# A change to a kernel

A Trainium2 kernel in raw Bass. Each change is traced through the code before it is run; then its result is given, and at the end why.

## The inputs

The reference program's inputs, by name, type and shape:

~~~text
x: float32 [16, 64, 512]
ctx_4096: float32 [16, 64, 512]
pos_BxS2: int32 [16, 64]
mask_BxSxS2_ik0: int32 [16, 64, 64]
L0_xattn_Wq: float32 [64, 64]
L0_xattn_bq: float32 [64]
L0_xattn_Wk: float32 [64, 64]
L0_xattn_bk: float32 [64]
L0_xattn_Wv: float32 [64, 64]
L0_xattn_bv: float32 [64]
L0_xattn_Wo: float32 [64, 64]
L0_xattn_bo: float32 [64]
L0_ffn_gate_w: float32 [512, 8]
L0_ffn_expert_w: float32 [8, 512, 512]
L1_ffn_gate_w: float32 [512, 8]
L1_ffn_up_w: float32 [512, 1024]
L1_ffn_down_w: float32 [1024, 512]
L1_ffn_fc1_w: float32 [512, 256]
L1_ffn_fc2_w: float32 [256, 512]
L1_ffn_expert_w: float32 [256, 256]
L1_ffn_ln_gamma: float32 [512]
L1_ffn_ln_beta: float32 [512]
L2_xattn_Wq: float32 [512, 4096]
L2_xattn_Wk: float32 [512, 1024]
L2_xattn_Wv: float32 [512, 1024]
L2_xattn_Wo: float32 [4096, 512]
L2_ffn_weight: float32 [512, 512]
L2_ffn_bias: float32 [512]
L2_ffn_centroids: float32 [64, 512]
L2_ffn_assignments: int32 [512]
L3_xattn_Wq: float32 [512, 512]
L3_xattn_bq: float32 [512]
L3_xattn_Wk: float32 [512, 512]
L3_xattn_bk: float32 [512]
L3_xattn_Wv: float32 [512, 512]
L3_xattn_bv: float32 [512]
L3_xattn_interference: float32 [16, 4, 4]
L3_xattn_amp: float32 [1]
L3_xattn_Wo: float32 [512, 512]
L3_xattn_bo: float32 [512]
L3_ffn_c1_w: float32 [16, 512]
L3_ffn_c2_w: float32 [1792, 16]
L3_ffn_w1: float32 [1792, 512]
L3_ffn_w2t: float32 [1792, 512]
~~~

## The kernel

This version passes the check below. Parts that the changes do not touch are left out, as marked.

~~~python
from contextlib import ExitStack
import numpy as np
import concourse.bass as bass
from concourse import mybir
F32 = mybir.dt.float32
F32R = mybir.dt.float32r
I32 = mybir.dt.int32
U32 = mybir.dt.uint32
ALU = mybir.AluOpType
ACT = mybir.ActivationFunctionType
AX = mybir.AxisListType.X
P = 128
B, S, D = 16, 64, 512
NT = B * S // P
DC = D // P
N = B * S
HALF = N // 2
EPS = 1e-5
NEG = -1e9
H0, WIN = 8, 16
HD0 = S // H0
PADL = WIN // 2
KW = D + WIN - 1
# ... lines 24 to 30 left out
INTER, BLK, RANK = 1792, 32, 16
NI = INTER // P
def chunked(w):
    k, n = w.shape
    return np.ascontiguousarray(w.reshape(k // P, P, n).transpose(1, 0, 2).reshape(P, -1))
def constants():
    k = np.arange(P)
    parts = {
        "ident": np.eye(P),
# ... lines 40 to 53 left out
    for name, a in parts.items():
        at[name] = (cols, cols + a.shape[1])
        cols += a.shape[1]
# ... lines 57 to 63 left out
def lay_out(i):
# ... lines 65 to 71 left out
    def rows(v):
        return np.broadcast_to(v[None, :], (P, v.shape[0]))
    a = {"x": chunked(x), "c": chunked(c), "ct": chunked(c.T), "const": constants()[0]}
# ... lines 75 to 81 left out
    a["ln1"] = np.concatenate([rows(f["L1_ffn_ln_gamma"]), rows(f["L1_ffn_ln_beta"])], 1)
# ... lines 83 to 87 left out
    a["pos"] = rows(f["pos_BxS2"].reshape(-1))
# ... lines 89 to 91 left out
    a["ffn2"] = np.concatenate([chunked(f["L2_ffn_weight"].T), chunked(f["L2_ffn_centroids"].T),
                                rows(f["L2_ffn_bias"])], 1)
    a["assign"] = rows(f["L2_ffn_assignments"])
# ... lines 95 to 98 left out
    inter = np.broadcast_to(inter, (DC, 4, P // 16, M3, M3)).reshape(DC, P, M3).transpose(1, 0, 2).reshape(P, -1)
    a["small3"] = np.concatenate([f[f"L3_xattn_b{n}"].reshape(DC, P).T for n in "qkv"]
                                 + [inter, rows(f["L3_xattn_amp"]), rows(f["L3_xattn_bo"])], 1)
    c1, c2 = np.zeros((D, 3 * BLK), np.float32), np.zeros((3 * BLK, INTER), np.float32)
    for j in range(3):
        c1[:, j * BLK:j * BLK + RANK] = f["L3_ffn_c1_w"].T
        c2[j * BLK:j * BLK + RANK] = f["L3_ffn_c2_w"].T
    a["c1"], a["c2"] = chunked(c1), c2
    a["w1"] = chunked(f["L3_ffn_w1"].T)
    a["w2"] = chunked(f["L3_ffn_w2t"])
    return {n: np.ascontiguousarray(v) for n, v in a.items()}
X, XT, CT, C, CONST = 0, 4096, 8192, 12288, 16384
CONST_AT = constants()[1]
NCONST = (max(b for _, b in CONST_AT.values()) + 7) // 8 * 8
SMALL = CONST + NCONST
R = (SMALL + 1024 + 7) // 8 * 8
WORDS = 53200
# ... lines 116 to 122 stand in the diff
        self.sem, self.base, self.total = sem, base, total
    def __call__(self, n):
        assert n > 0
        return self.sem, self.base + n
class Machine:
    def __init__(self, nc, ctx, dram, out):
        self.nc, self.ctx, self.dram, self.out = nc, ctx, dram, out
        self.at = (nc.sbuf_base + 31) // 32 * 32
        self.A = self.buf("arena", 0, R)
        self.plain, self.split, self.words = None, None, 0
        self.bank = ctx.enter_context(nc.psum_tensor("banks", [P, 8, 512], F32))
        self.spare, self.fresh = [], 156
        self.vector_self, self.vector_own = self.sem("vector_self"), 0
        self.half_set, self.var_done, self.rstd_done, self.xn_done = (
            self.sem(n) for n in ("half_set", "var_done", "rstd_done", "xn_done"))
        self.turned, self.xt_done = self.sem("turned"), self.sem("xt_done")
    def sem(self, name, total=None):
        if self.fresh:
            self.fresh -= 1
            s = Sem(self.ctx.enter_context(self.nc.semaphore(name)), 0, total)
        else:
            old = self.spare.pop(0)
            s = Sem(old.sem, old.base + old.total, total)
        if total:
            self.spare.append(s)
        return s
# ... lines 149 to 155 left out
    def f(self, at, n, *shape):
        if at < R:
            t = self.A[:, at:at + n]
        elif at < R + self.words:
            t = self.plain[:, at - R:at - R + n]
        else:
            return self.r(at, n, *shape).bitcast(F32)
        return shaped(t, shape)
    def r(self, at, n, *shape):
        at -= R + self.words
        assert at >= 0
        return shaped(self.split[:, at:at + n], shape)
    def const(self, name):
        lo, hi = CONST_AT[name]
        return self.A[:, CONST + lo:CONST + hi]
    def load(self, sp, to, src, sem, part=P):
        sp.dma_start(self.f(to, src.shape[-1])[0:part, :], src).then_inc(sem.sem, 16)
    def own(self, v, ins):
        ins.then_inc(self.vector_self.sem, 1)
        self.vector_own += 1
        v.wait_ge(*self.vector_self(self.vector_own))
    def moments(self, v, norm, t):
        f = self.f
        self.own(v, v.bn_stats(f(STAT + 6 * t, 6), f(X + t * D, D)))
        ins = v.bn_aggr(f(MEAN + 2 * t, 2), f(STAT + 6 * t, 6))
        if t % 4 == 3:
            self.own(v, ins)
            var = f(MEAN + 2 * (t - 3), 8, 4, 2)[:, :, 1]
            v.tensor_scalar(f(RSTD + t - 3, 4), var, EPS, None, ALU.add).then_inc(self.var_done.sem, 1)
# ... lines 185 to 189 left out
    def rsqrt_half(self, g, norm, h):
        f = self.f
        g.wait_ge(*self.var_done(2 * norm + h + 1))
        g.tensor_tensor(f(RSTD + 4 * h, 4), f(RSTD + 4 * h, 4), f(HALVES, 4), ALU.pow).then_inc(self.rstd_done.sem, 1)
    def scale(self, v, norm, xn):
        f = self.f
        for t in range(NT):
            if t % 4 == 0:
                v.wait_ge(*self.rstd_done(2 * norm + t // 4 + 1))
            v.tensor_scalar(f(xn + t * D, D), f(X + t * D, D), f(MEAN + 2 * t, 1), f(RSTD + t, 1), ALU.subtract,
                            ALU.mult).then_inc(self.xn_done.sem, 1)
def mm(pe, dst, lhsT, rhs, k=0, n=1):
    return pe.matmul(dst, lhsT=lhsT, rhs=rhs, start=(k == 0), stop=(k == n - 1))
def mm3(pe, dst, lhsT, rhs, k, n):
    for x, (i, j) in enumerate(((0, 0), (0, 1), (1, 0))):
        s = pe.matmul(dst, lhsT=lhsT[i], rhs=rhs[j], start=(k == 0 and x == 0), stop=(k == n - 1 and x == 2))
    return s
def stay_busy(m, pe, b, n):
    for _ in range(n):
        mm(pe, m.bank[:, b, 0:256], m.const("ident"), m.A[:, CONST:CONST + 256])
def turn4(m, pe, b, src):
    for c in range(DC):
        s = pe.transpose(m.bank[:, b, c * P:(c + 1) * P], src[:, c * P:(c + 1) * P], m.const("ident"))
    return s
def spread(t, count, step, n):
    return bass.AP(t.tensor, t.offset, [list(t.ap[0]), [step, count], [1, n]])
def attn0(m):
    f, A, bank, dram = m.f, m.A, m.bank, m.dram
    m.use("window", 2 * NT * KW + (1 + WIN) * D, 2 * WIN * D)
    K0, V0 = R, R + NT * KW
# ... lines 220 to 244 stand in the diff
    for what, t in todo:
        if what == "k" and t < 5:
            place[what, t] = t
        elif what == "q" and t in Q_BANK:
            place[what, t] = Q_BANK[t]
        else:
            place[what, t], ring = 5 + ring % 3, ring + 1
    cuts = [slice(c * P, (c + 1) * P) for c in range(4)]
    scale0 = HD0 ** -0.5
    bias0 = f(W0 + 4 * P, 4)
    dots = f(DOTS, WIN * D, WIN, D)
    hi, lo = m.r(ATT, WIN * D, WIN, D), m.r(ATT + WIN * D, WIN * D, WIN, D)
    def over_w(at, cut):
        return f(at, D)[:, cut].unsqueeze(1).broadcast_to([P, WIN, P])
    def sync(sp):
        m.load(sp, W0, dram["w0"], w0_in)
        for h in range(2):
            m.load(sp, C + h * 2048, dram["c"][:, h * 2048:(h + 1) * 2048], c_in[h])
        for h in range(2):
            m.load(sp, X + h * 2048, dram["x"][:, h * 2048:(h + 1) * 2048], x_in[h])
        m.load(sp, CONST, dram["const"], const_in)
    def tensor(pe):
        pe.wait_ge(*w0_in(16))
        for n, (what, t) in enumerate(todo):
# ... lines 269 to 276 left out
            mm(pe, bank[:, b, :], f(W0 + "qkv".index(what) * P, P),
               f((XT if what == "q" else C) + t * D, D)).then_inc(proj_mm.sem, 1)
        pe.wait_ge(*const_in(16))
        pe.wait_ge(*proj_out(24))
        at = CONST + CONST_AT["selw"][0] + P - 16
        begun = set()
        for w in range(WIN):
            if w >= 3:
                pe.wait_ge(*max_done(w - 2))
            for t in TURN:
                if t in ON_G:
                    pe.wait_ge(*prod_g(w * 3 + ON_G.index(t) + 1))
                else:
                    pe.wait_ge(*prod_v(w * 3 + [t in ts for ts in ON_V].index(True) + 1))
                sel = A[:, at - 16 * (t % 2):at - 16 * (t % 2) + 32]
                second = (w, t // 2) in begun
                begun.add((w, t // 2))
                pe.matmul(bank[t // 2 * 32:t // 2 * 32 + 32, 5 + w % 3, :], lhsT=sel, rhs=f(PROD + t * D, D),
                          start=not second, stop=second).then_inc(dots_mm.sem, 1)
# ... lines 296 to 335 stand in the diff
                v.wait_ge(*m.rstd_done(t // 4 + 1))
            v.tensor_scalar(f(XT + t * D, D), f(X + t * D, D), f(MEAN + 2 * t, 1), f(RSTD + t, 1), ALU.subtract,
                            ALU.mult).then_inc(m.xn_done.sem, 1)
        def top(w):
            v.wait_ge(*dots_out(w + 1))
            if w:
                v.wait_ge(*max_done(w))
            else:
                v.wait_ge(*pads_set(5))
            v.tensor_tensor(f(TOP, D), bank[:, 5 + w % 3, :], f(TOP, D), ALU.max).then_inc(max_done.sem, 1)
        v.wait_ge(*x_in[0](16))
        for t in range(4):
            m.moments(v, 0, t)
        v.wait_ge(*x_in[1](16))
        m.moments(v, 0, 4)
        for t in range(4):
            scale(t)
        for t in range(5, NT):
            m.moments(v, 0, t)
        for t in range(4, NT):
            scale(t)
        v.wait_ge(*pads_set(4))
        for w in range(WIN):
            for i, ts in enumerate(ON_V):
                t, n = ts[0], len(ts)
                if w == 0:
                    v.wait_ge(*proj_out(todo.index(("q", ts[-1])) + 1))
                else:
                    v.wait_ge(*dots_mm(NT * (w - 1) + TURN.index(ts[-1]) + 1))
                step = ts[-1] - t
                v.tensor_tensor(spread(f(PROD + t * D, D), n, step * D, D), bank[:, Q_BANK[t]:Q_BANK[t] + n, :],
                                spread(f(K0 + t * KW + w, D), n, step * KW, D), ALU.mult).then_inc(prod_v.sem, 1)
                if i == 1 and w:
                    top(w - 1)
        top(WIN - 1)
# ... lines 371 to 417 stand in the diff
        for at in (K0, V0):
            kv = f(at, NT * KW, NT, KW)
            g.memset(kv[:, :, 0:PADL], 0.0).then_inc(pads_set.sem, 1)
            g.memset(kv[:, :, PADL + D:KW], 0.0).then_inc(pads_set.sem, 1)
        g.memset(f(TOP, D), -3e38).then_inc(pads_set.sem, 1)
        m.rsqrt(g, 0)
        g.wait_ge(*pads_set(4))
        for w in range(WIN):
            for t in ON_G:
                if w == 0:
                    g.wait_ge(*proj_out(todo.index(("q", t)) + 1))
                else:
# ... lines 430 to 455 stand in the diff
        act.wait_ge(*w0_in(16))
        for n, (what, t) in enumerate(todo):
            act.wait_ge(*proj_mm(n + 1))
            b = bank[:, place[what, t], :]
            if what == "q":
                to = b if t in Q_BANK else f(XT + t * D, D)
            else:
                to = f((K0 if what == "k" else V0) + t * KW + PADL, D)
            j = "qkv".index(what)
            act.activation(to, b, ACT.Identity, bias=bias0[:, j:j + 1]).then_inc(proj_out.sem, 1)
        for w in range(WIN):
            act.wait_ge(*dots_mm(NT * (w + 1)))
            act.activation(f(DOTS + w * D, D), bank[:, 5 + w % 3, :], ACT.Copy).then_inc(dots_out.sem, 1)
        act.activation(seltr[:, :], f(CONST + CONST_AT["selt"][0], NT * P), ACT.Copy).then_inc(selt_done.sem, 1)
        for c, cut in enumerate(cuts):
# ... lines 471 to 477 stand in the diff
def gate_rows(m, act, mm_sem, mm_at, out_sem, to):
    for h in range(2):
        act.wait_ge(*mm_sem(mm_at + h + 1))
        act.activation(m.f(to + h * HALF, HALF)[0:E0, :], m.bank[0:E0, 4 + h, :], ACT.Copy).then_inc(out_sem.sem, 1)
def gate_turn(m, pe, rows_done, turned, to):
    pe.wait_ge(*rows_done(2))
    for t in range(NT):
        s = pe.transpose(m.bank[:, 7, t * E0:(t + 1) * E0], m.f(to + t * P, P)[0:E0, :], m.const("ident")[0:E0, 0:E0])
    s.then_inc(turned.sem, 1)
def ffn0(m):
    f, r, A, bank, dram = m.f, m.r, m.A, m.bank, m.dram
    LOT = DC * D
    XN, WREP = R, R + 4096
    GATE = R + 4096 + 128
    LOG = GATE + 32
    TOP8, IDX, TMP = LOG + 64, LOG + 128, LOG + 192
# ... lines 494 to 501 left out
    ghi, glo, gate_mm, rows_done, gate_turned = (
        m.sem(f"ffn0_{n}", k) for n, k in (("ghi", 1), ("glo", 1), ("gate_mm", 2), ("rows", 2), ("gturned", 1)))
# ... lines 504 to 523 left out
    def tensor(pe):
# ... lines 525 to 538 left out
        for e in range(E0):
            pe.wait_ge(*elo(e + 1))
            for t in range(NT):
                if e:
                    pe.wait_ge(*x_done((e - 1) * NT + t + 1))
                elif t == 7:
# ... lines 545 to 548 left out
    def vector(v):
        v.wait_ge(*start)
        m.scale(v, 1, XN)
        for t in range(NT):
            v.wait_ge(*m.xt_done(t + 1))
            v.tensor_tensor(xs[1][:, :, t * P:(t + 1) * P], bank[:, t % 4, :].rearrange("p (c n) -> p c n", c=DC),
                            xs[0][:, :, t * P:(t + 1) * P].bitcast(F32), ALU.subtract).then_inc(xlo.sem, 1)
        v.wait_ge(*ghi(1))
        v.tensor_tensor(r(GS + 32, 32), f(GATE, 32), r(GS, 32).bitcast(F32), ALU.subtract).then_inc(glo.sem, 1)
# ... lines 558 to 566 left out
        v.tensor_tensor(f(TMP, NT), top[:, :, 1], top[:, :, 0], ALU.subtract).then_inc(gap_done.sem, 1)
        v.wait_ge(*frac_done(1))
        m.own(v, v.tensor_scalar(f(TMP + 8, NT), f(TMP, NT), 1.0, None, ALU.add))
        m.own(v, v.reciprocal(f(TMP + 8, NT), f(TMP + 8, NT)))
        m.own(v, v.tensor_tensor(f(TMP, NT), f(TMP, NT), f(TMP + 8, NT), ALU.mult))
# ... lines 572 to 574 left out
        for j, weight in ((0, TMP + 8), (1, TMP)):
            m.own(v, v.tensor_tensor(pick[j], m.const("iota8").unsqueeze(2).broadcast_to([P, E0, NT]),
                                     idx[:, :, j].unsqueeze(1).broadcast_to([P, E0, NT]), ALU.is_equal))
            m.own(v, v.tensor_tensor(pick[j], pick[j], f(weight, NT).unsqueeze(1).broadcast_to([P, E0, NT]), ALU.mult))
        v.tensor_tensor(f(WREP, 64, E0, NT), pick[0], pick[1], ALU.add).then_inc(wrep_done.sem, 1)
# ... lines 580 to 582 left out
        for e in range(E0):
            for t in range(NT):
                v.wait_ge(*expert_mm(e * NT + t + 1))
                x = f(X + t * D, D)
                v.scalar_tensor_tensor(x, bank[:, t, :], f(WREP + e * NT + t, 1), x, ALU.mult, ALU.add).then_inc(x_done.sem, 1)
                if e == E0 - 1:
                    v.wait_ge(*x_done(e * NT + t + 1))
                    m.moments(v, 2, t)
# ... lines 591 to 617 left out
    def pool(g):
        g.wait_ge(*start)
        for e in range(E0):
            g.wait_ge(*ehi(e + 1))
            g.tensor_tensor(r(EXS + e % 2 * 2 * LOT + LOT, LOT), f(STAGED + e % 3 * LOT, LOT),
                            r(EXS + e % 2 * 2 * LOT, LOT).bitcast(F32), ALU.subtract).then_inc(elo.sem, 1)
# ... lines 624 to 630 left out
GATEH, GATEL, LOG1, TOP1, RW1, NMAX1, KSUM1 = (W0 + x for x in (0, 32, 64, 128, 192, 200, 208))
def attn1(m):
    f, A, bank, dram = m.f, m.A, m.bank, m.dram
    KE, XN, KV, KET = R, R + 4096, R + 8192, R + 28672
# ... lines 635 to 637 left out
    ups = [m.buf(f"up1_{n}", at, DC * INT1, F32R) for n, at in (("hi", UPH), ("lo", UP))]
    downs = [m.buf(f"down1_{n}", at, NU1 * D, F32R) for n, at in (("hi", DOWNH), ("lo", DOWN))]
    mixs = [m.buf(f"latent1_{n}", at, DC * D, F32R) for n, at in (("hi", MH), ("lo", ML))]
    gates = [m.buf(f"gate1_{n}", at, DC * E0, F32R) for n, at in (("hi", GATEH), ("lo", GATEL))]
# ... lines 642 to 653 left out
    wide_mm, q_done, o_mm, x_done = (m.sem(f"attn1_{n}", NT) for n in ("wide_mm", "q", "o_mm", "x"))
# ... lines 655 to 660 left out
    def tensor(pe):
# ... lines 662 to 670 left out
        for t in range(NT):
# ... lines 672 to 675 left out
            for c in range(DC):
                s = mm(pe, bank[:, 2 + t % 2, 0:P], f(KET + c * N + t * P, P), f(CT + c * N + t * P, P), c, DC)
            s.then_inc(kv_mm.sem, 1)
        for t in range(NT):
            at = CONST + CONST_AT["selw"][0] + P - 16 - 16 * (t % 2)
            pe.wait_ge(*xe_done(t + 1))
            s = mm(pe, bank[t // 2 * 32:t // 2 * 32 + 32, 4, :], A[:, at:at + 32], f(XN + t * D, D), t % 2, 2)
        s.then_inc(sums_mm.sem, 1)
        pe.wait_ge(*lat_in(16))
        for j in range(NL):
            for k in range(NL):
                s = mm(pe, bank[:, 6 + j, :], f(EXT + k * LAT1 + j * P, P), f(FC2 + k * D, D), k, NL)
            s.then_inc(prod_mm.sem, 1)
        pe.wait_ge(*rsum_done(1))
        def widen(t):
# ... lines 691 to 693 left out
            mm(pe, bank[:, t % 2, :], A[:, at:at + P], f(KE, D)).then_inc(wide_mm.sem, 1)
        def mix(c, k):
            if k == 0 and c >= 2:
                pe.wait_ge(*mix_out(c - 1))
            s = mm(pe, bank[:, 5 - c % 2, :], f(FC1T + k * D + c * P, P), f(PROD1 + k * D, D), k, NL)
# ... lines 699 to 703 left out
        for t in range(NT):
# ... lines 705 to 709 left out
            mm(pe, bank[:, 6 + t % 2, :], f(KV + t * P, P), f(XN + t * D, D)).then_inc(o_mm.sem, 1)
            mix(t // NL, t % NL)
    def vector(v):
        v.wait_ge(*ke_done(NT))
        m.own(v, v.reciprocal(f(KSUM, NT), f(KSUM, NT)))
        v.wait_ge(*m.rstd_done(2 * 2 + 2))
        m.own(v, v.tensor_tensor(f(NBIAS, NT), f(MEAN, 2 * NT, NT, 2)[:, :, 0], f(RSTD, NT), ALU.mult))
        v.tensor_scalar(f(NBIAS, NT), f(NBIAS, NT), -1.0, None, ALU.mult).then_inc(nbias_done.sem, 1)
        for t in range(NT):
            v.wait_ge(*kv_mm(t + 1))
            v.scalar_tensor_tensor(f(KV + t * P, P), bank[:, 2 + t % 2, 0:P], f(KSUM + t, 1), m.const("block8"),
                                   ALU.mult, ALU.mult).then_inc(kv_done.sem, 1)
        v.wait_ge(*sums_mm(1))
        v.reciprocal(f(KE, D), bank[:, 4, :]).then_inc(rsum_done.sem, 1)
        def query(t):
            v.wait_ge(*wide_mm(t + 1))
            xq = f(XN + t * D, D)
            v.tensor_tensor(xq, xq, bank[:, t % 2, :], ALU.mult).then_inc(q_done.sem, 1)
        query(0)
        for t in range(NT):
# ... lines 730 to 732 left out
            x = f(X + t * D, D)
            v.tensor_tensor(x, bank[:, 6 + t % 2, :], x, ALU.add).then_inc(x_done.sem, 1)
            v.wait_ge(*x_done(t + 1))
            m.moments(v, 3, t)
    def scalar(act):
# ... lines 738 to 742 left out
        for t in range(NT):
            act.activation(f(XN + t * D, D), f(X + t * D, D), ACT.Exp, scale=f(RSTD + t, 1),
# ... lines 745 to 751 left out
        for hi, at, done in ((ups[0], UP, up_hi), (downs[0], DOWN, down_hi)):
            for k in range(4):
                act.activation(hi[:, k * 1024:(k + 1) * 1024], f(at + k * 1024, 1024), ACT.Copy).then_inc(done.sem, 1)
# ... lines 755 to 761 left out
    def pool(g):
        def low_of(pair, at, done, out, k):
            cut = slice(k * 1024, (k + 1) * 1024)
            g.wait_ge(*done(k + 1))
            g.tensor_tensor(pair[1][:, cut], f(at + k * 1024, 1024), pair[0][:, cut].bitcast(F32),
                            ALU.subtract).then_inc(out.sem, 1)
# ... lines 768 to 770 left out
        g.tensor_tensor(gates[1][:, :], f(GATE, DC * E0), gates[0][:, :].bitcast(F32), ALU.subtract).then_inc(gate_lo.sem, 1)
        for k in range(4):
            low_of(downs, DOWN, down_hi, down_lo, k)
        for c in range(DC):
            if c >= 2:
                m.rsqrt_half(g, 3, c - 2)
            cut = slice(c * D, (c + 1) * D)
            g.wait_ge(*mix_hi(c + 1))
            g.tensor_tensor(mixs[1][:, cut], f(MIXF + c % 2 * D, D), mixs[0][:, cut].bitcast(F32),
                            ALU.subtract).then_inc(mix_lo.sem, 1)
    m.end = x_done(NT)
    return tensor, vector, scalar, pool, sync
def ffn1(m):
    f, bank, dram = m.f, m.bank, m.dram
# ... lines 785 to 787 left out
    xs = [shaped(m.buf(f"x1_{n}", at, DC * N, F32R)[:, :], (DC, N)) for n, at in (("hi", XT), ("lo", R))]
# ... lines 789 to 792 left out
    gate_mm, rows_done, gate_turned, rw_done = (
        m.sem(f"ffn1_{n}", k) for n, k in (("gate_mm", 2), ("rows", 2), ("gturned", 1), ("rw", 1)))
# ... lines 795 to 887 left out
    def vector(v):
        v.wait_ge(*start)
        def scale(t):
# ... lines 891 to 894 left out
            v.tensor_scalar(f(XN + t % 4 * D, D), f(X + t * D, D), f(MEAN + 2 * t, 1), f(RSTD + t, 1), ALU.subtract,
                            ALU.mult).then_inc(m.xn_done.sem, 1)
        def x_low(t):
            v.wait_ge(*m.xt_done(8 + t + 1))
            v.tensor_tensor(xs[1][:, :, t * P:(t + 1) * P], bank[:, t % 4, :].rearrange("p (c n) -> p c n", c=DC),
                            xs[0][:, :, t * P:(t + 1) * P].bitcast(F32), ALU.subtract).then_inc(xlo.sem, 1)
# ... lines 901 to 907 left out
        def square(n):
            v.wait_ge(*relu_out(n + 1))
            sq = f(SQ[n % 2], HALF)
            v.tensor_tensor(sq, sq, bank[:, n % 4, :], ALU.mult).then_inc(sq_out.sem, 1)
# ... lines 912 to 918 left out
        v.tensor_tensor(f(RW, NT), top[:, :, 0], top[:, :, 1], ALU.add).then_inc(rw_done.sem, 1)
        for n in range(1, NU1):
            square(n)
        def total(t):
# ... lines 923 to 925 left out
            v.tensor_tensor(y, bank[:, t % 4, :], y, ALU.add).then_inc(ln_var.sem, 1)
# ... lines 927 to 929 left out
            v.tensor_scalar(f(RSTD + t, 1), f(MEAN + 2 * t + 1, 1), EPS, None, ALU.add).then_inc(ln_var.sem, 1)
        def normal(t):
            v.wait_ge(*ln_rstd(t + 1))
            v.tensor_scalar(y_of(t), y_of(t), f(MEAN + 2 * t, 1), f(RSTD + t, 1), ALU.subtract, ALU.mult).then_inc(ln_y.sem, 1)
        def final(t):
# ... lines 935 to 937 left out
            v.tensor_tensor(x, y_of(t), x, ALU.add).then_inc(x_done.sem, 1)
            v.wait_ge(*x_done(t + 1))
            m.moments(v, 4, t)
        def positions():
# ... lines 942 to 947 left out
            v.tensor_tensor(ropes[1][:, :], f(ROPE, 1024), ropes[0][:, :].bitcast(F32), ALU.subtract).then_inc(rope_lo.sem, 1)
# ... lines 949 to 1009 left out
    def pool(g):
        def h_low(n):
            g.wait_ge(*h_hi(n + 1))
            g.tensor_tensor(hs[1][:, n % NU1, :], f(SQ[n % 2], HALF), hs[0][:, n % NU1, :].bitcast(F32),
                            ALU.subtract).then_inc(h_lo.sem, 1)
        def beta(t):
            x = f(X + t * D, D)
            g.tensor_tensor(x, x, f(BETA, D), ALU.add).then_inc(beta_done.sem, 1)
        def rstd(t):
            g.wait_ge(*ln_var(2 * t + 2))
            g.tensor_tensor(f(RSTD + t, 1), f(RSTD + t, 1), f(HALVES, 1), ALU.pow).then_inc(ln_rstd.sem, 1)
        def gamma(t):
            y = y_of(t)
            g.wait_ge(*ln_y(t + 1))
            g.tensor_tensor(y, y, f(LN1, D), ALU.mult).then_inc(ln_g.sem, 1)
# ... lines 1025 to 1056 left out
def attn2(m):
    f, r, bank, dram, nc = m.f, m.r, m.bank, m.dram, m.nc
    STG_Q, STG_O, STG_KV = R, R + 2048, R + 4096
    QT, SC = XT, C + 2048
# ... lines 1061 to 1063 left out
    KT = CONST + CONST_AT["selt"][0]
# ... lines 1065 to 1068 left out
    LQ, LA = DC * QH2 * D2, QH2 * HALF
# ... lines 1070 to 1084 left out
    score_read, sub_done, exp_done, sum_done, att_done, turn_out = (
        m.sem(f"attn2_{n}") for n in ("score_read", "sub", "exp", "sum", "att", "turn_out"))
# ... lines 1087 to 1098 left out
    def group_load(sp, g, lo, hi, to, sem):
        sp.dma_start(f(to, hi - lo), dram["attn2"][g, :, lo:hi]).then_inc(sem.sem, 16)
# ... lines 1101 to 1116 left out
    def tensor(pe):
# ... lines 1118 to 1136 left out
        def k_rows(g, h):
            to = take(("k", g, h, 0))
# ... lines 1139 to 1141 left out
        def q_rows(g, q, h, between=None, pieces=False):
            to = take(("q", g, q, h))
# ... lines 1144 to 1152 left out
        def v_rows(g, h):
            to = take(("v", g, h, 0))
# ... lines 1155 to 1166 left out
        def turn(g, h):
            for k in range(2):
                pe.wait_ge(*att_done(2 * g + h + 1))
# ... lines 1170 to 1177 left out
        def apply(g, h):
            for k in range(2):
                pe.wait_ge(*bank_a(2 * g + h + 1))
                pe.wait_ge(*turn_out(2 * (2 * g + h) + k + 1))
                pair = [take(("a", g, h, 2 * k + b2)) for b2 in range(2)]
                for bp in (2 * k, 2 * k + 1):
                    for b2, to in enumerate(pair):
                        rows = slice(b2 * 64, b2 * 64 + 64)
# ... lines 1186 to 1189 left out
        def output(g, t, h):
            vector_has(pe, ("a", g, h, 1 if t < 2 else 3))
            to = take(("o", g, t, h))
# ... lines 1193 to 1253 left out
    def vector(v):
        v.wait_ge(*start)
        m.scale(v, 4, C)
        for t in range(NT):
            v.wait_ge(*m.xt_done(16 + t + 1))
            v.tensor_tensor(xs[1][:, :, t * P:(t + 1) * P], bank[:, 4 + t % 4, :].rearrange("p (c n) -> p c n", c=DC),
                            xs[0][:, :, t * P:(t + 1) * P].bitcast(F32), ALU.subtract).then_inc(xlo.sem, 1)
            if t == 3:
                v.wait_ge(*wq_hi(1))
                v.tensor_tensor(wqs[1], f(STG_Q, LQ), wqs[0].bitcast(F32), ALU.subtract).then_inc(wq_lo0.sem, 1)
        v.wait_ge(*rope_out(4))
        def rotary_cos(u):
            i, h = at_turn[u], u[2] if u[0] == "k" else u[3]
            v.wait_ge(*rot_copied(i + 1))
            v.tensor_tensor(f(QC + i % 2 * HALF, HALF), bank[:, place(u), :], COS[:, h * HALF:(h + 1) * HALF],
                            ALU.mult).then_inc(bank_v.sem, 1)
        def rotary_add(u):
            i, h = at_turn[u], u[2] if u[0] == "k" else u[3]
            rot, qc = f(ROT + i % 2 * HALF, HALF), f(QC + i % 2 * HALF, HALF)
            if u[0] == "k":
                to = f(KT + h * HALF, HALF)
            else:
                to = f(QT + h * QH2 * HALF, QH2 * HALF, 8, QH2, S)[:, :, u[2], :]
# ... lines 1277 to 1279 left out
            v.tensor_tensor(to, qc, rot, ALU.add).then_inc(rot_add.sem, 1)
# ... lines 1281 to 1283 left out
        def softmax_top(g, h):
# ... lines 1285 to 1287 left out
            rows, top = f(sc, 1024, 16, 64), f(SOFT + 32 * h, 16)
            v.wait_ge(*score_mm(2 * g + h + 1))
            v.tensor_tensor(s4, bank[:, 4:6, :].rearrange("p a (b h k) -> p (a b) h k", b=2, h=2), mk,
                            ALU.mult).then_inc(score_read.sem, 1)
# ... lines 1292 to 1294 left out
            v.tensor_tensor(rows, rows, top.unsqueeze(2).broadcast_to([P, 16, 64]), ALU.subtract).then_inc(sub_done.sem, 1)
        def softmax_sum(g, h):
            rows, tot = f(SC + h * 1024, 1024, 16, 64), f(SOFT + 32 * h + 16, 16)
            v.wait_ge(*exp_done(2 * g + h + 1))
            m.own(v, v.tensor_reduce(tot, rows, axis=AX, op=ALU.add))
            v.reciprocal(tot, tot).then_inc(sum_done.sem, 1)
        def apply_low(g, h, pieces=range(4)):
            for j in pieces:
                u = ("a", g, h, j)
                k, b2 = j // 2, j % 2
                lo, hi = (x[:, :, 2 * k * P:(2 * k + 2) * P].rearrange("p h (b c q) -> p b h c q", b=2, c=2)[:, :, :, b2, :]
                          for x in (ats[1], ats[0]))
                v.wait_ge(*at_hi(8 * g + 4 * h + j + 1))
                v.tensor_tensor(lo, bank[:, place(u), :].rearrange("p (b h q) -> p b h q", b=2, h=QH2),
                                hi.bitcast(F32), ALU.subtract).then_inc(bank_v.sem, 1)
        def output_add(g, t, h):
# ... lines 1311 to 1313 left out
            v.tensor_tensor(x, bank[:, place(u), :], x, ALU.add).then_inc(bank_v.sem, 1)
# ... lines 1315 to 1319 left out
        for g in range(G2):
            nxt = g + 1 < G2
            v.wait_ge(*wo_hi(g + 1))
            v.tensor_tensor(wos[1], f(STG_O, LQ), wos[0].bitcast(F32), ALU.subtract).then_inc(wo_lo.sem, 1)
# ... lines 1324 to 1354 left out
    def scalar(act):
# ... lines 1356 to 1358 left out
        for j, to in ((0, COS), (1, SIN)):
            for h in range(2):
                act.wait_ge(*rope_mm(2 * j + h + 1))
                act.activation(to[:, h * HALF:(h + 1) * HALF], bank[:, 4 + 2 * j + h, :], ACT.Copy).then_inc(rope_out.sem, 1)
# ... lines 1363 to 1375 left out
        def exps(g, h):
            rows = f(SC + h * 1024, 1024)
            act.wait_ge(*sub_done(2 * g + h + 1))
            act.activation(rows, rows, ACT.Exp, scale=scale2).then_inc(exp_done.sem, 1)
# ... lines 1380 to 1387 left out
        def apply_high(g, h):
            for j in range(4):
                u = "a", g, h, j
                k, b2 = j // 2, j % 2
                hi = ats[0][:, :, 2 * k * P:(2 * k + 2) * P].rearrange("p h (b c q) -> p b h c q", b=2, c=2)[:, :, :, b2, :]
# ... lines 1393 to 1429 left out
    def pool(g_):
        def rotary(u):
# ... lines 1432 to 1434 left out
            g_.tensor_tensor(rot, rot, SIN[:, h * HALF:(h + 1) * HALF], ALU.mult).then_inc(rot_sin.sem, 1)
        def divide(g, h):
            rows, tot = f(SC + h * 1024, 1024, 16, 64), f(SOFT + 32 * h + 16, 16)
            g_.wait_ge(*sum_done(2 * g + h + 1))
            g_.tensor_tensor(rows, rows, tot.unsqueeze(2).broadcast_to([P, 16, 64]), ALU.mult).then_inc(att_done.sem, 1)
# ... lines 1440 to 1442 left out
        for g in range(G2):
# ... lines 1444 to 1449 left out
            if nxt:
                g_.wait_ge(*wq_hi(g + 2))
                for lo in (0, LQ // 2):
                    cut = slice(lo, lo + LQ // 2)
                    g_.tensor_tensor(wqs[1][:, cut], f(STG_Q, LQ)[:, cut], wqs[0][:, cut].bitcast(F32),
                                     ALU.subtract).then_inc(wq_lo.sem, 1)
# ... lines 1456 to 1467 left out
MIX, SI, BVB = R + 11296, R + 8736, R + 6144
def ffn2(m):
    f, bank, dram = m.f, m.bank, m.dram
    WT, CENT, XN = R + 12288, C + 2048, R + 19456
# ... lines 1472 to 1476 left out
    ahot_done, dots_mm, sub_done, exp_done = (
        m.sem(f"ffn2_{n}") for n in ("ahot", "dots_mm", "sub", "exp"))
# ... lines 1479 to 1491 left out
    def tensor(pe):
# ... lines 1493 to 1521 left out
        mm(pe, bank[:, 5, :], f(QSEL + 32, P)[0:NCL, :], f(AHOT, D)[0:NCL, :]).then_inc(rsel_mm.sem, 1)
        for t in range(3, NT):
            dense(t)
    def vector(v):
# ... lines 1526 to 1533 left out
        v.tensor_scalar(f(AHOT, D), f(ASG, D), m.const("posid")[:, 0:1], None, ALU.is_equal).then_inc(ahot_done.sem, 1)
# ... lines 1535 to 1541 left out
            v.tensor_tensor(mix, mix, m.const("ident"), ALU.add)
# ... lines 1543 to 1548 left out
        m.own(v, v.tensor_reduce(top8, b7, axis=AX, op=ALU.max))
        v.tensor_tensor(dt, b7, wide8, ALU.subtract).then_inc(sub_done.sem, 1)
        v.wait_ge(*exp_done(1))
        m.own(v, v.tensor_reduce(top8, dt, axis=AX, op=ALU.add))
# ... lines 1553 to 1556 left out
        m.own(v, v.tensor_reduce(top8, dt, axis=AX, op=ALU.max))
        v.wait_ge(*count_mm(1))
        m.own(v, v.tensor_scalar(f(QSEL + 16, 1)[0:NCL, :], bank[0:NCL, 6, 0:1], 0.0, None, ALU.is_gt))
        v.tensor_scalar(f(QSEL + 32, P)[0:NCL, :], f(ONES, P)[0:NCL, :], f(QSEL + 16, 1)[0:NCL, :], None,
                        ALU.mult).then_inc(csel_done.sem, 1)
        def with_bias(t):
# ... lines 1563 to 1565 left out
            v.tensor_tensor(f(YS[t % 2], D), bank[:, t % 4, :], f(CENT + DC * NCL, D), ALU.add).then_inc(y_done.sem, 1)
        with_bias(0)
        for t in range(NT):
# ... lines 1569 to 1572 left out
            v.scalar_tensor_tensor(x, f(YS[t % 2], D), f(QSEL + t, 1), x, ALU.mult, ALU.add).then_inc(x_done.sem, 1)
            v.wait_ge(*x_done(t + 1))
            m.moments(v, 6, t)
    def scalar(act):
# ... lines 1577 to 1581 left out
        act.wait_ge(*sub_done(1))
        act.activation(f(DT, 512), f(DT, 512), ACT.Exp, scale=10.0).then_inc(exp_done.sem, 1)
        act.wait_ge(*rsel_mm(1))
        act.activation(f(RSEL, D), bank[:, 5, :], ACT.Copy).then_inc(rsel_done.sem, 1)
    def pool(g):
        m.rsqrt(g, 5)
        g.wait_ge(*rsel_done(1))
        for t in range(NT):
            y = f(YS[t % 2], D)
            g.wait_ge(*y_done(t + 1))
            g.tensor_tensor(y, y, f(RSEL, D), ALU.mult).then_inc(sel_done.sem, 1)
# ... lines 1593 to 1597 left out
def attn3(m):
    f, A, bank, dram = m.f, m.A, m.bank, m.dram
    BQK, BKM, BVS = R + 8760, R + 8768, R + 6656
    FW = {"k": R + 24576, "q": R + 26624, "v": R + 28672}
    KX, QT, VN, OT, XN = R + 12288, R + 16384, C, R + 20480, R + 20480
# ... lines 1603 to 1613 left out
    zero_set, vx_done, score_mm, score_read, exp_done = (
# ... lines 1615 to 1638 left out
    def tensor(pe):
# ... lines 1640 to 1644 left out
        for i, w in enumerate("vkq"):
            for c in range(DC):
# ... lines 1647 to 1649 left out
                for T in range(DC):
                    to, mix = bank[:, 4 + n % 4, T * P:(T + 1) * P], f(MIX + T * P, P)
                    if w == "v":
                        to, mix = to.rearrange("p (h m d) -> p h m d", h=4, m=M3), by_state(MIX + T * P)
# ... lines 1654 to 1692 left out
        def score(j):
# ... lines 1694 to 1700 left out
            for p in range(2):
                for b2 in range(2):
                    b = 4 * u + 2 * p + b2
                    for h in range(4):
                        rows = slice(32 * h, 32 * h + 32)
# ... lines 1706 to 1708 left out
        def turn(j, h):
            pe.wait_ge(*exp_done(j + 1))
# ... lines 1711 to 1770 left out
    def vector(v):
# ... lines 1772 to 1774 left out
        v.tensor_tensor(f(BKM, 16, DC, M3), f(BQK + 4, DC).unsqueeze(2).broadcast_to([P, DC, M3]),
                        m.const("is_m").unsqueeze(1).broadcast_to([P, DC, M3]), ALU.mult).then_inc(mask_bias.sem, 1)
        for t in range(NT):
            v.wait_ge(*vn_mm(t + 1))
            v.tensor_tensor(f(VN + t * D, D), bank[:, t, :], f(BVS, D), ALU.add).then_inc(vn_out.sem, 1)
        def top(j):
# ... lines 1781 to 1788 left out
            v.tensor_tensor(pr, scores, top.unsqueeze(2).broadcast_to([P, 32, S]), ALU.subtract).then_inc(score_read.sem, 1)
        def divide(j):
            T, u = j // UN, j % UN
            v.wait_ge(*o_mm(j + 1))
            v.reciprocal(f(INV, 256), bank[:, 6, 256:512]).then_inc(inv_done.sem, 1)
            v.wait_ge(*inv_done(j + 1))
            v.tensor_tensor(f(OT + T * N + u * 256, 256), bank[:, 6, 0:256], f(INV, 256), ALU.mult).then_inc(ot_done.sem, 1)
# ... lines 1796 to 1803 left out
    def scalar(act):
# ... lines 1805 to 1827 left out
        def exps(j):
            pr = f(PR[j], 2048)
            act.wait_ge(*score_read(j + 1))
            act.activation(pr, pr, ACT.Exp, scale=scale3).then_inc(exp_done.sem, 1)
# ... lines 1832 to 1862 left out
    def pool(g):
        g.memset(f(ONE, 64), 0.0).then_inc(zero_set.sem, 1)
        for t in range(NT):
            x = f(X + t * D, D)
            g.wait_ge(*m.xn_done(40 + t + 1))
            g.tensor_tensor(x, x, f(SM3 + 29, D), ALU.add).then_inc(bo_done.sem, 1)
# ... lines 1869 to 1893 left out
def ffn3(m):
    f, bank, dram = m.f, m.bank, m.dram
# ... lines 1896 to 1904 left out
    low, lowh = m.buf("low_stacked", XN, N, F32R), m.buf("low_high", XN + 1024, N, F32R)
# ... lines 1906 to 1913 left out
    hturned, ht_hi, ht_lo, out_mm, x_done = (m.sem(f"ffn3_{n}") for n in ("hturned", "ht_hi", "ht_lo", "out_mm", "x"))
    units = [(t, j, min(D, INTER - j * D)) for t in range(NT) for j in range(4)]
    NU = len(units)
    def sync(sp):
# ... lines 1918 to 1920 left out
        for t in range(NT):
            sp.wait_ge(*x_done(t + 1))
            sp.dma_start(m.out[t * P:(t + 1) * P, :], f(X + t * D, D)).then_inc(stored.sem, 16)
        sp.wait_ge(*stored(16 * NT))
    def tensor(pe):
# ... lines 1926 to 1946 left out
        def inter(u):
# ... lines 1948 to 1950 left out
            mm(pe, bank[:, u % 2, 0:wd], low[0:96, t * P:(t + 1) * P], c2s[0:96, j * D:j * D + wd]).then_inc(inter_mm.sem, 1)
# ... lines 1952 to 1959 left out
        def out(w):
# ... lines 1961 to 1971 left out
            s.then_inc(out_mm.sem, 1)
# ... lines 1973 to 2007 left out
    def vector(v):
        v.wait_ge(*c1_hi(1))
        v.tensor_tensor(c1s[1][:, :], f(C1S, DC * 96), c1s[0][:, :].bitcast(F32), ALU.subtract).then_inc(c1_lo.sem, 1)
        def add_wo(t):
# ... lines 2012 to 2014 left out
            v.tensor_tensor(x, bank[:, t % 4, :], x, ALU.add).then_inc(wo_add.sem, 1)
            v.wait_ge(*wo_add(t + 1))
            m.moments(v, 7, t)
        def scale(t):
            if t % 4 == 0:
                v.wait_ge(*m.rstd_done(2 * 7 + t // 4 + 1))
            v.tensor_scalar(f(XNS[t], D), f(X + t * D, D), f(MEAN + 2 * t, 1), f(RSTD + t, 1), ALU.subtract,
                            ALU.mult).then_inc(m.xn_done.sem, 1)
        def x_low(t):
            v.wait_ge(*m.xt_done(40 + t + 1))
            v.tensor_tensor(xs[1][:, :, t * P:(t + 1) * P], bank[:, 4 + t % 4, :].rearrange("p (c n) -> p c n", c=DC),
                            xs[0][:, :, t * P:(t + 1) * P].bitcast(F32), ALU.subtract).then_inc(xlo.sem, 1)
# ... lines 2027 to 2037 left out
        v.tensor_tensor(c2s[32:64, :], f(C2, INTER)[32:64, :], c2h[32:64, :].bitcast(F32),
                        ALU.subtract).then_inc(c2_lo.sem, 1)
        for t in range(4, NT):
            scale(t)
        def low_part(h):
            v.wait_ge(*low_hi(h + 1))
            v.tensor_tensor(low[64:96, h * HALF:(h + 1) * HALF], bank[64:96, 7 * h, :],
                            lowh[64:96, h * HALF:(h + 1) * HALF].bitcast(F32), ALU.subtract).then_inc(low_lo.sem, 1)
        def pick(u):
# ... lines 2047 to 2050 left out
            rows = bank[:, u % 2, 0:wd].rearrange("p (n k) -> p n k", k=BLK)
            v.wait_ge(*inter_mm(u + 1))
            m.own(v, v.tensor_reduce(tops, rows, axis=AX, op=ALU.max))
            v.tensor_tensor(blocks, rows, tops.unsqueeze(2).broadcast_to([P, nb, BLK]), ALU.is_equal).then_inc(inter_read.sem, 1)
        def mask(w):
# ... lines 2056 to 2066 left out
            v.scalar_tensor_tensor(f(HS + w % 2 * D, wd), bank[:, 2 + w % 2, 0:wd], 0.0, eq,
                                   ALU.max, ALU.mult).then_inc(h_read.sem, 1)
        def h_low(w):
            wd = units[w][2]
            cut = slice(w % 2 * D, w % 2 * D + wd)
            v.wait_ge(*ht_hi(w + 1))
            if w >= 2:
                v.wait_ge(*out_mm(w - 1))
            v.tensor_tensor(hts[1][:, cut], bank[:, 4 + w % 2, 0:wd], hts[0][:, cut].bitcast(F32),
                            ALU.subtract).then_inc(ht_lo.sem, 1)
# ... lines 2077 to 2096 left out
    def scalar(act):
# ... lines 2098 to 2108 left out
        def w2_high(j):
            lo, hi = j * 4 * D, min(K2, (j + 1) * 4 * D)
# ... lines 2111 to 2114 left out
        for rows in (slice(0, 32), slice(64, 96)):
# ... lines 2116 to 2125 left out
        def low_high(h):
            act.wait_ge(*low_mm(h + 1))
            cut = slice(h * HALF, (h + 1) * HALF)
# ... lines 2129 to 2133 left out
        for w in range(NU):
            wd = units[w][2]
            cut = slice(w % 2 * D, w % 2 * D + wd)
# ... lines 2137 to 2142 left out
    def pool(g):
# ... lines 2144 to 2147 left out
        def w2_low(k):
            lo, hi = k * D, (k + 1) * D
# ... lines 2150 to 2194 left out
~~~

## The check

Each version is built for the chip and then run in the instruction-level simulator with its race detector on. The run must end, and the outputs must be finite and agree with the reference within bounds. A version can fail by a data race, a semaphore race, a deadlock, NaN or inf, wrong values, a read of memory that it has not written, or a refusal by the build. The simulator fills memory that was never written with NaN and refuses most reads of bytes that still belong to an earlier tile.

## Change 1, to the kernel above

~~~diff
--- before.py
+++ after.py
@@ -116,7 +116,7 @@
 STAT, MEAN, RSTD, HALVES, NBIAS, W0 = SMALL, SMALL + 48, SMALL + 64, SMALL + 72, SMALL + 80, SMALL + 96
 SOFT = SMALL + 960
 def shaped(t, shape):
-    names = "abcd"[:len(shape)]
+    names = "abc"[:len(shape)]
     return t.rearrange(f"p ({' '.join(names)}) -> p {' '.join(names)}", **dict(zip(names, shape))) if shape else t
 class Sem:
     def __init__(self, sem, base=0, total=None):
@@ -220,25 +220,27 @@
     TOP, PROD = V0 + NT * KW, CT
     DOTS = TOP + D
     ATT = DOTS + WIN * D
-    SUM, MOM = PROD + 2048, W0 + 520
-    SLOTS = [K0 + 1024 * i for i in range(4)] + [XT + 1024 * i for i in range(4)]
-    CUT = D // 2
+    SLOTS, SUM = [DOTS + j * 2 * D for j in range(8)] + [K0 + j * 2 * D for j in range(4)], PROD + 2048
+    sizes = (4, 2, 2, 4, 2, 2)
+    groups = [(p * WIN + sum(sizes[:i]), n) for p in range(4) for i, n in enumerate(sizes)]
+    sums = [(first, pair) for first, size in groups for pair in (((0, 1), (2, 3), (0, 2)) if size == 4 else ((0, 1),))]
+    summed = {first + pair[1]: n for n, (first, pair) in enumerate(sums)}
+    last_sum = {first: n for n, (first, pair) in enumerate(sums)}
     seltr = m.buf("selt_split", CT, NT * P, F32R)
     w0_in, const_in = m.sem("w0_in", 16), m.sem("const_in", 16)
     x_in, c_in = [m.sem(f"x_in{h}", 16) for h in range(2)], [m.sem(f"c_in{h}", 16) for h in range(2)]
     pads_set, proj_mm, proj_out = (m.sem(n, k) for n, k in (("pads_set", 5), ("proj_mm", 24), ("proj_out", 24)))
     prod_v, prod_g, dots_mm, dots_out, max_done = (
         m.sem(n, k) for n, k in (("prod_v", 48), ("prod_g", 48), ("dots_mm", 128), ("dots_out", 16), ("max", 16)))
-    sub_done, exp_done, sum_mm, sum_done, hi_done = (
-        m.sem(n, 4) for n in ("sub", "exp0", "sum_mm", "sum_done", "att_hi"))
-    att_v, att_g, low_v, low_g = (m.sem(n, 2) for n in ("att_v", "att_g", "att_low_v", "att_low_g"))
+    sub_done, exp_done, sum_mm, sum_done, att_done, hi_done, low_done = (
+        m.sem(n, 4) for n in ("sub", "exp0", "sum_mm", "sum_done", "att", "att_hi", "att_low"))
     selt_done, wide_mm, av_done, pair_done, out_mm = (
-        m.sem(n, k) for n, k in (("selt_done", 1), ("wide_mm", 64), ("av_done", 64), ("pair_done", 32), ("out0_mm", 32)))
+        m.sem(n, k) for n, k in (("selt_done", 1), ("wide_mm", 64), ("av_done", 64), ("pair_done", len(sums)), ("out0_mm", len(groups))))
     add_done = m.sem("add0_done", NT)
     ON_V, ON_G = ((0, 2), (4, 6), (7,)), (1, 3, 5)
     Q_BANK = {0: 0, 2: 1, 4: 2, 6: 3, 7: 4}
     TURN = (0, 2, 1, 4, 6, 3, 7, 5)
-    SUM_BANK = (0, 1, 6, 7)
+    PAIRS = ((0, 2), (1, 3), (4, 6), (5, 7))
     todo = ([("k", t) for t in range(NT)] + [("v", t) for t in range(4)] + [("q", t) for t in range(NT)]
             + [("v", t) for t in range(4, NT)])
     place, ring = {}, 0
@@ -296,40 +298,37 @@
         for c, cut in enumerate(cuts):
             pe.wait_ge(*exp_done(c + 1))
             for w in range(WIN):
-                s = mm(pe, bank[:, SUM_BANK[c], 0:P], m.const("ident"), dots[:, w, cut], w, WIN)
+                s = mm(pe, bank[:, c, 0:P], m.const("ident"), dots[:, w, cut], w, WIN)
             s.then_inc(sum_mm.sem, 1)
-        stay_busy(m, pe, 4, 10)
+        stay_busy(m, pe, 7, 22)
         pe.wait_ge(*selt_done(1))
-        pe.wait_ge(*sum_done(2))
-        pe.wait_ge(*low_v(2))
+        pe.wait_ge(*low_done(4))
         def to_out(k):
-            p = k // 8
-            pe.wait_ge(*pair_done(k + 1))
-            if k == 8:
-                pe.wait_ge(*sum_done(4))
-            if k % 8 == 0 and p >= 2:
+            first, size = groups[k]
+            p, i = k // len(sizes), k % len(sizes)
+            pe.wait_ge(*pair_done(last_sum[first] + 1))
+            if i == 0 and p >= 2:
                 pe.wait_ge(*add_done(2 * (p - 1)))
-            for i in range(2):
-                s = mm(pe, bank[:, 4 + p % 2 * 2 + i, :], f(W0 + 3 * P, P), f(SLOTS[2 * k % 8] + i * D, D), k % 8, 8)
+            for x in range(2):
+                s = mm(pe, bank[:, 4 + p % 2 * 2 + x, :], f(W0 + 3 * P, P), f(SLOTS[first % 12] + x * D, D), i, len(sizes))
             s.then_inc(out_mm.sem, 1)
+        due = [first + size - 1 + (6 if size == 4 else 4) for first, size in groups]
         for n in range(4 * WIN):
-            half, q, w = n // (2 * WIN), n // WIN % 2, n % WIN
+            p, w = n // WIN, n % WIN
             if n >= 2:
                 pe.wait_ge(*av_done(n - 1))
-            if n == 2 * WIN:
-                pe.wait_ge(*low_g(2))
-            for i in range(2):
-                for x, part in enumerate((hi, lo)):
-                    for j in range(2):
-                        t = 4 * q + 2 * j + i
-                        rows = slice(t // 2 * 32, t // 2 * 32 + 32)
-                        s = pe.matmul(bank[:, n % 2 * 2 + j, i * CUT:(i + 1) * CUT], lhsT=seltr[rows, t * P:(t + 1) * P],
-                                      rhs=part[rows, w, half * CUT:(half + 1) * CUT], start=x == 0, stop=x == 1)
+            for x, part in enumerate((hi, lo)):
+                for i, t in enumerate(PAIRS[p]):
+                    rows = slice(t // 2 * 32, t // 2 * 32 + 32)
+                    s = pe.matmul(bank[:, n % 2 * 2 + i, :], lhsT=seltr[rows, t * P:(t + 1) * P], rhs=part[rows, w, :],
+                                  start=x == 0, stop=x == 1)
             s.then_inc(wide_mm.sem, 1)
-            if n % 2 and n >= 5:
-                to_out((n - 5) // 2)
-        to_out(30)
-        to_out(31)
+            for k in range(len(groups)):
+                if due[k] == n:
+                    to_out(k)
+        for k in range(len(groups)):
+            if due[k] >= 4 * WIN:
+                to_out(k)
     def vector(v):
         def scale(t):
             if t % 4 == 0:
@@ -371,47 +370,40 @@
         v.wait_ge(*max_done(WIN))
         for cut in cuts:
             v.tensor_tensor(dots[:, :, cut], dots[:, :, cut], over_w(TOP, cut), ALU.subtract).then_inc(sub_done.sem, 1)
-        def inverse(c):
+        def divide(c):
             v.wait_ge(*sum_mm(c + 1))
-            v.reciprocal(f(SUM, D)[:, cuts[c]], bank[:, SUM_BANK[c], 0:P]).then_inc(sum_done.sem, 1)
-        for c in range(2):
-            inverse(c)
+            v.reciprocal(f(SUM, D)[:, cuts[c]], bank[:, c, 0:P]).then_inc(sum_done.sem, 1)
             v.wait_ge(*sum_done(c + 1))
-            v.tensor_tensor(dots[:, :, cuts[c]], dots[:, :, cuts[c]], over_w(SUM, cuts[c]), ALU.mult).then_inc(att_v.sem, 1)
-        for c in range(2):
+            v.tensor_tensor(dots[:, :, cuts[c]], dots[:, :, cuts[c]], over_w(SUM, cuts[c]), ALU.mult).then_inc(att_done.sem, 1)
+        def low(c):
             v.wait_ge(*hi_done(c + 1))
             v.tensor_tensor(lo[:, :, cuts[c]], dots[:, :, cuts[c]], hi[:, :, cuts[c]].bitcast(F32),
-                            ALU.subtract).then_inc(low_v.sem, 1)
-        inverse(2)
-        inverse(3)
+                            ALU.subtract).then_inc(low_done.sem, 1)
+        divide(0)
+        for c in range(1, 4):
+            divide(c)
+            low(c - 1)
+        low(3)
         def add(p):
-            half, q = p // 2, p % 2
-            v.wait_ge(*out_mm(8 * (p + 1)))
-            for i in range(2):
-                x = f(X + (4 * q + 2 * i) * D, 2 * D, 2, D)[:, :, half * CUT:(half + 1) * CUT]
-                v.scalar_tensor_tensor(x, bank[:, 4 + p % 2 * 2 + i, :].rearrange("p (t n) -> p t n", t=2),
-                                       bias0[:, 3:4], x, ALU.add, ALU.add).then_inc(add_done.sem, 1)
-            for i in range(4):
-                t = 4 * q + i
-                v.wait_ge(*add_done(2 * p + i // 2 + 1))
-                ins = v.bn_stats(f(MOM + 12 * t + 6 * half, 6), f(X + t * D + half * CUT, CUT))
-                if half:
-                    m.own(v, ins)
-                    ins = v.bn_aggr(f(MEAN + 2 * t, 2), f(MOM + 12 * t, 12))
-            if half:
-                m.own(v, ins)
-                v.tensor_scalar(f(RSTD + 4 * q, 4), f(MEAN + 8 * q, 8, 4, 2)[:, :, 1], EPS, None,
-                                ALU.add).then_inc(m.var_done.sem, 1)
+            v.wait_ge(*out_mm(len(sizes) * (p + 1)))
+            for i, t in enumerate(PAIRS[p]):
+                x = f(X + t * D, D)
+                v.scalar_tensor_tensor(x, bank[:, 4 + p % 2 * 2 + i, :], bias0[:, 3:4], x, ALU.add,
+                                       ALU.add).then_inc(add_done.sem, 1)
+            for i, t in enumerate(PAIRS[p]):
+                v.wait_ge(*add_done(2 * p + i + 1))
+                m.moments(v, 1, t)
         for n in range(4 * WIN):
-            half, q, w = n // (2 * WIN), n // WIN % 2, n % WIN
+            p, w = n // WIN, n % WIN
             v.wait_ge(*wide_mm(n + 1))
-            if n >= 8:
-                v.wait_ge(*out_mm((n - 8) // 2 + 1))
-            v.tensor_tensor(f(SLOTS[n % 8], 1024, 4, CUT), bank[:, n % 2 * 2:n % 2 * 2 + 2, :].rearrange(
-                "p b (t n) -> p (b t) n", t=2), spread(f(V0 + 4 * q * KW + half * CUT + w, CUT), 4, KW, CUT),
-                ALU.mult).then_inc(av_done.sem, 1)
-            if w == 7 and n >= WIN:
-                add(n // WIN - 1)
+            if n - 12 in summed:
+                v.wait_ge(*pair_done(summed[n - 12] + 1))
+            elif n >= 12:
+                v.wait_ge(*out_mm([first for first, size in groups].index(n - 12) + 1))
+            v.tensor_tensor(f(SLOTS[n % 12], 2 * D, 2, D), bank[:, n % 2 * 2:n % 2 * 2 + 2, :],
+                            spread(f(V0 + PAIRS[p][0] * KW + w, D), 2, 2 * KW, D), ALU.mult).then_inc(av_done.sem, 1)
+            if w == 7 and p:
+                add(p - 1)
         add(3)
     def pool(g):
         g.memset(f(HALVES, NT), -0.5).then_inc(m.half_set.sem, 1)
@@ -430,26 +422,11 @@
                     g.wait_ge(*dots_mm(NT * (w - 1) + TURN.index(t) + 1))
                 g.tensor_tensor(f(PROD + t * D, D), f(XT + t * D, D), f(K0 + t * KW + w, D),
                                 ALU.mult).then_inc(prod_g.sem, 1)
-        def divide(c):
-            g.wait_ge(*sum_done(c + 1))
-            g.tensor_tensor(dots[:, :, cuts[c]], dots[:, :, cuts[c]], over_w(SUM, cuts[c]), ALU.mult).then_inc(att_g.sem, 1)
-        def low(c):
-            g.wait_ge(*hi_done(c + 1))
-            g.tensor_tensor(lo[:, :, cuts[c]], dots[:, :, cuts[c]], hi[:, :, cuts[c]].bitcast(F32),
-                            ALU.subtract).then_inc(low_g.sem, 1)
-        for k in range(2 * WIN):
-            a, b = f(SLOTS[2 * k % 8], 1024), f(SLOTS[2 * k % 8 + 1], 1024)
-            g.wait_ge(*av_done(2 * k + 2))
-            g.tensor_tensor(a, a, b, ALU.add).then_inc(pair_done.sem, 1)
-            if k == 1:
-                divide(2)
-            if k == 5:
-                divide(3)
-            if k == 8:
-                low(2)
-            if k == 12:
-                low(3)
-            if k == 28:
+        for n, (first, (to_step, other_step)) in enumerate(sums):
+            to, other = (f(SLOTS[(first + x) % 12], 2 * D) for x in (to_step, other_step))
+            g.wait_ge(*av_done(first + other_step + 1))
+            g.tensor_tensor(to, to, other, ALU.add).then_inc(pair_done.sem, 1)
+            if n == len(sums) - 6:
                 m.rsqrt_half(g, 1, 0)
         m.rsqrt_half(g, 1, 1)
     def scalar(act):
@@ -471,7 +448,7 @@
             act.wait_ge(*sub_done(c + 1))
             act.activation(dots[:, :, cut], dots[:, :, cut], ACT.Exp, scale=scale0).then_inc(exp_done.sem, 1)
         for c, cut in enumerate(cuts):
-            act.wait_ge(*(att_v(c + 1) if c < 2 else att_g(c - 1)))
+            act.wait_ge(*att_done(c + 1))
             act.activation(hi[:, :, cut], dots[:, :, cut], ACT.Copy).then_inc(hi_done.sem, 1)
     m.end = add_done(NT)
     return tensor, vector, scalar, pool, sync
~~~

### Trace

1. The diff, in order.
- `shaped`: names go from "abcd" to "abc".
- Slots: 12 of 1024 words, eight over DOTS and four over K0. MOM and CUT go; `sizes`, `groups`, `sums`, `summed`, `last_sum` arrive.
- Semaphores: att_v/att_g/low_v/low_g become att_done/low_done (4 each); pair_done counts len(sums), out_mm counts len(groups).
- Tensor: sums go to banks 0-3, stay_busy to bank 7, whole-row wide matmuls to banks 0-3, outputs to banks 4-7 by group.
- Vector: all four divide/low cuts, products by pair, `add` by whole tile.
- Pool: divide/low removed; a tree of sums over slots.
- Scalar: waits att_done.

2. `shaped`. Do any callers pass four sizes? Printed calls pass at most three, such as `f(QT + ..., 8, QH2, S)`; splits into more dims use `rearrange` directly. Some callers are left out, so this stays a small open risk.

3. Counts. The sizes sum to 16, giving group firsts 0,4,6,8,12,14 plus 16p, 24 groups in all. Sums per p: 3+1+1+3+1+1 = 10, so 40. The pool loop increments pair_done 40 times. `to_out` runs once per k, 24 increments. wide_mm and av_done get 64 each, add_done 8. All match the declared totals, which matters because `Sem` reuse adds `old.total`.

4. Space. `use` gives 2*8*527 + 17*512 = 17136 plain words. DOTS = R+8944, and its eight slots end at R+17136, exactly the end. K0's four slots end at R+4096, below V0 = R+4216. Inside bounds.

5. May slot 0 overwrite `dots`? Product 0 waits `wide_mm(1)`; PE first waits `low_done(4)`. `low(3)` waits `hi_done(4)`, which waits `att_done(4)`, after `sum_mm(4)`. PE, ScalarE and VectorE reads of dots are all covered. The K0 slots are safe too, since all K products finished before max_done(16).

6. Banks 0-3 for sums: their last q reads are the w=15 products, waited by dots_mm and so before exp_done. `divide(c)` reads bank c while PE may write another bank. Wide matmuls begin after low_done(4), so after all reciprocals. Bank 7: its dots were read by ScalarE and VectorE before the subtractions, and exp_done covers both. Later users of bank 7 are on PE. Closed.

7. Wide matmuls. At n=0, t=0 uses rows 0:32 into bank 0 and t=2 rows 32:64 into bank 1; each bank receives hi with start, then lo with stop. Different row tiles therefore use different banks. At n=32 rows become 64:96 and 96:128, and `av_done(31)` covers products through n=30, the former users of banks 0-1. Output width 512 fits one bank.

8. Products. `spread(f(V0 + PAIRS[p][0] * KW + w, D), 2, 2 * KW, D)` takes tiles 0/2, 1/3, 4/6, 5/7, matching PAIRS. At p=3, w=15 the second run ends at 7*527+15+512 = 8*527, inside V. One PSUM input and one SBUF input are legal for VectorE.

9. Slot reuse. n=12 reuses product 0's slot and waits out_mm(1). n=13 waits pair_done(1). n=14 is product 2, `summed[2]` = 2, waits pair_done(3), the (0,2) sum. n=15 waits pair_done(2). n=16 is first 4, waits out_mm(2). A middle trip, n=20, is first 8 and waits out_mm(4). At the end n=63 maps to 51, the fourth of group 48, and waits its (2,3) sum. All readers are covered.

10. Can it deadlock? due for the firsts is 9,9,11,17,17,19. n=12 needs out_mm(1), issued after wide 9, and n=20 needs out_mm(4), issued after wide 17. `add(0)` runs at n=23 and needs out_mm(6), issued after wide 19. k=12 at due 41 needs add_done(2), from add(0). k=18 at due 57 needs add_done(4), from add(1) at n=39. The last dues, 65,65,67, run in the tail loop. No cycle.

11. Moments run in order 0,2,1,3,4,6,5,7. t=3 comes last of its four and t=7 last of the others, so the variance read behind `own` sees complete values. `rsqrt_half(g, 1, 0)` runs after sum index 34, needing var_done(3) from add(1), available without products past 39. Closed.

12. The pool tree. For group 0 the queue holds:
 - sum 0: wait av_done(2); slot0 += slot1.
 - sum 1: wait av_done(4); slot2 += slot3.
 - sum 2: wait av_done(3); slot0 += slot2.
 Does anything order sum 2's reads after the pool's own writes of slots 0 and 2? The only wait is `g.wait_ge(*av_done(first + other_step + 1))`, a VectorE count already passed at sum 1. `g.tensor_tensor(to, to, other, ALU.add).then_inc(pair_done.sem, 1)` increments pair_done, but no pool wait reads it. The removed loop added each fresh pair once and had no such read-after-write.

13. Could the engine's own order close it? The operands cover the same partitions, so each Q7 core reads what that core wrote; the Trainium skill's GPSIMD page warns of stale reads when a different core wrote them, and that case is absent here. That page also says completion does not hold back the next Pool instruction, and it gives no guarantee that a core's write has landed before its next read. So queue order supplies no completion edge for the detector.

14. The kernel points the same way. HALVES is set by the pool with `half_set` and, in the printed lines, read only by pool `pow` instructions. The pool also waits `pads_set(4)` on its own memsets before reading the padded K rows. VectorE routes dependent pairs through `m.own`. The three-step tree lacks any counterpart, and recurs eight times, first in group 0. PE's `pair_done(3)` wait protects the later read by the matmul; it does not order sum 2 after sums 0 and 1.

15. Weighing. Banks, counts, slot recycling and progress close. The first fault expected is sum 2 of group 0, reading slots 0 and 2 with no edge from the pool writes just before; it stands on every schedule if the detector tracks completion within the pool as it appears to. If it takes pool order as sufficient, values would be right, since same-core data flows in sequence. The lesser risk is a hidden four-size `shaped` caller. The forecast is a data race.

Verdict before the run: it fails with a data race (chance of passing: 30 in 100).

### Result

The version failed with a data race.

~~~text
RaceCondition: Single-core race (core 0)
READ(window_50) without proper synchronization with prior op WRITE(window_50) which is Pool instruction #62, but this READ is only synchronized with Pool instructions through #61.
Prior Instruction I-1522 :  PL TensorTensor wait:S[av_done]>=2 out=[dt.float32@window_50_set+8944:[[17136, 128], [1, 1024]]] in=[dt.float32@window_50_set+8944:[[17136, 128], [1, 1024]], dt.float32@window_50_set+9968:[[17136, 128], [1, 1024]]] op=AluOpType.add  update:S[pair_done]++1
Current Instruction I-1526 :  PL TensorTensor wait:S[av_done]>=3 out=[dt.float32@window_50_set+8944:[[17136, 128], [1, 1024]]] in=[dt.float32@window_50_set+8944:[[17136, 128], [1, 1024]], dt.float32@window_50_set+10992:[[17136, 128], [1, 1024]]] op=AluOpType.add  update:S[pair_done]++1
~~~

## Trying a fix

Step 12 found it: I-1526, waiting `av_done` >= 3, is sum 2 of group 0, and its in-place read at offset 8944 lacks an edge from I-1522, sum 0, Pool #62. Waiting for `pair_done(n)` before each (0, 2) sum also orders sum 1's write at offset 10992.

~~~diff
--- before.py
+++ after.py
@@ -426,4 +426,6 @@
             to, other = (f(SLOTS[(first + x) % 12], 2 * D) for x in (to_step, other_step))
             g.wait_ge(*av_done(first + other_step + 1))
+            if other_step == 2:
+                g.wait_ge(*pair_done(n))
             g.tensor_tensor(to, to, other, ALU.add).then_inc(pair_done.sem, 1)
             if n == len(sums) - 6:
~~~

At n = 2 the wait counts sums 0 and 1, the writers of both operands; the same edge covers all eight three-step trees. Those increments come from earlier Pool instructions, so no cycle arises, and the total stays 40. The remaining risks are a left-out caller of `shaped` with four sizes and the shifted reuse of semaphores in later stages, since this stage now makes two fewer. Neither shows a fault in printed lines, so a pass is likely. Chance of passing: 87 in 100.

The patched version passed the check.

The run confirms that the race is gone and that counts, slots and the left-out `shaped` callers pass the check; it was not run on a chip. The patch cures the fault with a real completion edge and keeps the whole change. It gives up a little overlap: the third sum of a tree no longer starts on any Pool core before the second has completed. The printed code shows no second place to mend.

## Why change 1 failed

The deciding rule is that Pool queue order is not completion. The message shows that the check applies it to Pool's own reads. Before the change each Pool sum added a fresh pair of products once, so `av_done` alone protected it.

The Trainium skill's GPSIMD page agrees that completion does not hold back the next Pool instruction, but its measured stale read needs a different core. Here all operands cover the same 128 partitions, so each core rereads its own bytes; harm on a chip is unclear (not run).

The trace in hindsight. The forecast was right, and by the real cause, found in step 12. Step 6 is false at "Later users of bank 7 are on PE": `add(1)` and `add(3)` read bank 4+2+1 = 7 on VectorE, ordered by `out_mm`. The other counts recompute: 40 sums, 24 groups, 17136 words, dues 9,9,11,17,17,19. Steps 13 and 14 inferred the detector's rule from the page and the code; the message confirms it. Step 2 rested on left-out callers. The patched version keeps the `shaped` edit, so that doubt is settled for the check, as are slot recycling, banks and progress.

To carry over. To carry over: when pairwise Pool additions become a tree, list for every sum which operands an earlier Pool sum wrote, and require a wait or an explicit drain between the two: a wait must be ordered after that earlier sum's completion; a wait on the producer of the original products alone does not cover it.
